# A change to a kernel

A Trainium2 kernel in raw Bass. Each change is traced through the code before it is run; then its result is given, and at the end why.

## The inputs

From the reference program:

~~~python
kernel_name = 'mk_decoder_postln_d2_seqx_r8_4c7071'
~~~

The reference program's inputs, by name, type and shape:

~~~text
x: float32 [8, 256, 128]
ctx_1024: float32 [8, 512, 128]
mask_BxS2_ff1: float32 [8, 512]
L0_attn_w_qkv: float32 [384, 128]
L0_attn_w_proj: float32 [128, 128]
L0_attn_b_proj: float32 [128]
L0_attn_rel_bias: float32 [257, 16]
L0_xattn_cos: float32 [512, 32]
L0_xattn_sin: float32 [512, 32]
L0_xattn_ln_lat_g: float32 [128]
L0_xattn_ln_lat_b: float32 [128]
L0_xattn_ln_ctx_g: float32 [128]
L0_xattn_ln_ctx_b: float32 [128]
L0_xattn_Wq: float32 [128, 1024]
L0_xattn_Wkv: float32 [128, 2048]
L0_xattn_Wo: float32 [1024, 128]
L0_xattn_bo: float32 [128]
L0_ffn_weight: float32 [128, 128]
L0_ffn_ln_gamma: float32 [128]
L0_ffn_ln_beta: float32 [128]
L1_attn_Wi: float32 [128, 128]
L1_attn_bi: float32 [128]
L1_attn_Ws: float32 [128, 128]
L1_attn_bs: float32 [128]
L1_attn_Wo: float32 [128, 128]
L1_attn_bo: float32 [128]
L1_attn_A: float32 [128, 128]
L1_attn_B: float32 [128, 128]
L1_attn_C: float32 [128, 128]
L1_xattn_wq: float32 [128, 128]
L1_xattn_wk: float32 [128, 128]
L1_xattn_wv: float32 [128, 128]
L1_xattn_ln_gamma: float32 [128]
L1_xattn_ln_beta: float32 [128]
L1_xattn_dense_w: float32 [128, 128]
L1_xattn_dense_b: float32 [128]
L1_ffn_weight: float32 [128, 128]
L1_ffn_bias: float32 [128]
~~~

## The kernel

This version passes the check below. Parts that the changes do not touch are left out, as marked.

~~~python
from collections import namedtuple
from contextlib import ExitStack
import numpy as np
import concourse.bass as bass
from concourse import mybir
F32 = mybir.dt.float32
F32R = mybir.dt.float32r
BF16 = mybir.dt.bfloat16
U32 = mybir.dt.uint32
ALU = mybir.AluOpType
ACT = mybir.ActivationFunctionType
AX_X = mybir.AxisListType.X
B, T, D = 8, 256, 128
S = 512
P = 128
QT = T // P
KB = S // P
NT = B * QT
H = 16
# ... lines 20 to 23 left out
DH = 64
HALF = DH // 2
# ... lines 26 to 37 left out
EPS_LN = 1e-5
# ... lines 39 to 45 left out
S_EXP = (range(10, 14), range(14, 19), range(19, 24), range(24, 29))
# ... lines 47 to 79 left out
def number_jobs():
    jobs, queries_done, keys_done, done, bank, last_of_bank = {}, [], [], {"act": 0, "dve": 0}, None, {}
    def add(key, kind, target, second):
# ... lines 83 to 102 left out
SELF_NORMS = 3
UNITS = 2 * PAIRS
HALVES = 2 * PAIRS
Z_FIRST = 512
# ... lines 107 to 109 left out
WINDOWS = T // WINDOW_STEPS
# ... lines 111 to 116 left out
        self.eng, self.sem, self.k = eng, sem, 0
    def link(self, instruction):
        self.k += 1
        instruction.then_inc(self.sem, 1)
        self.eng.wait_ge(self.sem, self.k)
def rows(ap, parts, offset, dims):
    return bass.AP(tensor=ap.tensor, offset=ap.offset + offset, ap=[list(parts)] + [list(d) for d in dims])
def decoder(nc, a, out):
    with ExitStack() as ctx:
        def sb(name, shape, dt=F32):
            return ctx.enter_context(nc.sbuf_tensor(name, shape, dt))
        def sem(name):
            return ctx.enter_context(nc.semaphore(name))
# ... lines 130 to 139 left out
        minus_half = sb("minus_half", [P, 8])
        minus_one = sb("minus_one", [P, 4])
        epsilons = sb("epsilons", [P, 3, 8])
# ... lines 143 to 180 left out
        row_rec = sb("row_rec", [P, QT, H, HD])
        rec_t = sb("rec_t", [P, T])
        xbp = sb("xbp", [P, QT, D])
        x1 = sb("x1", [P, QT, D])
        pt = sb("pt", [P, 2, 512])
        o0 = sb("o0", [P, T])
        ctx_t = sb("ctx_t", [P, S])
        cn = sb("cn", [P, KB, D])
        cn_raw = ctx_t
# ... lines 190 to 199 stand in the diff
        keep_pair = sb("keep_pair", [P, B, KB, 2])
        y = sb("y", [P, QT, D])
        lat = sb("lat", [P, QT, D])
        lat_raw = x_t
        lat_s = sb("lat_s", [P, 2, 2, T], F32R)
        k_cos = sb("k_cos", [P, S])
        k_sin = sb("k_sin", [P, S])
        kr = sb("kr", [P, 2, S])
        qh = sb("qh", [P, 2, T])
# ... lines 209 to 212 left out
        on = sb("on", [P, PAIRS, T])
        x2 = sb("x2", [P, NT, D])
# ... lines 215 to 220 left out
        x5 = prob1[:, 8:16, :].rearrange("p k (t d) -> p (k t) d", d=D)
# ... lines 222 to 227 left out
        f_all = v[:, :, :, :].rearrange("p g k c -> p (g k c)").rearrange("p (t d) -> p t d", d=D)
        x4 = f_all
        x4_rows = bias_mask[:, :, :].rearrange("p h c -> p (h c)")[:, 0:WINDOWS * D].rearrange("p (t d) -> p t d", d=D)
# ... lines 231 to 235 left out
        small = sb("small", [P, 16])
        den = sb("den", [P, H])
        (F_MAX, F_SUM, F_ALL, BETA, INV_BETA, F_INV, F_SCALE, Q_DOWN, Q_MAX, Q_SCALE, Q_INV) = (
# ... lines 239 to 241 left out
        peak = sb("peak", [P, 5])
        tail_bias = sb("tail_bias", [P, 8])
        scaled = prob0[:, :, :]
        scaled_down = prob[:, 1, :, :].rearrange("p k (t d) -> p (k t) d", d=D)
        level = f_all
# ... lines 247 to 286 left out
        dense_rstd = sem("dense_rstd")
        dense_normed = sem("dense_normed")
        dense_ready = sem("dense_ready")
        x5_ready = sem("x5_ready")
        x5_var = sem("x5_var")
        x5_rstd = sem("x5_rstd")
        x5_last = sem("x5_last")
        w_top_ready = sem("w_top_ready")
        w_top_full = sem("w_top_full")
        q_scale_ready = sem("q_scale_ready")
        scaled_ready = sem("scaled_ready")
        red_ready = sem("red_ready")
        ident16_ready = sem("ident16_ready")
# ... lines 300 to 305 stand in the diff
        weights_in = sem("weights_in")
        ctx_cols_in = sem("ctx_cols_in")
        scratch_out = sem("scratch_out")
        bias_in = sem("bias_in")
        x_in = sem("x_in")
        ctx_in = sem("ctx_in")
        a_full = sem("a_full")
        a_free = sem("a_free")
        d_full = sem("d_full")
        d_free = sem("d_free")
        var_ready = sem("var_ready")
        rstd_ready = sem("rstd_ready")
# ... lines 318 to 357 left out
        out_done = sem("out_done")
# ... lines 359 to 372 left out
        def _(sp):
            loads = {first_in: 0, weights_in: 0, ctx_cols_in: 0}
            def load(dst, src, slow=False, signal=weights_in):
                loads[signal] += 1
                sp.dma_start(dst, src, allow_slow_non_contiguous=slow).then_inc(signal, 16)
# ... lines 378 to 389 left out
            sp.dma_start(xb[:, :, :], a["x"][0].rearrange("(k p) d -> p k d", p=P)).then_inc(x_in, 16)
            sp.dma_start(cb[:, :, :], a["ctx_1024"][0].rearrange("(k p) d -> p k d", p=P)).then_inc(ctx_in, 16)
# ... lines 392 to 396 left out
            sp.wait_ge(d_free, 2)
            sp.dma_start(scratch, rel_row).then_inc(scratch_out, 16)
            row("L1_xattn_ln_gamma", l1_g)
            row("L1_xattn_ln_beta", l1_b)
            sp.wait_ge(scratch_out, 16)
            sp.dma_start(bias_mask[:, :, :], rows(scratch, (1, P), 0, [(SCRATCH, H), (1, BAND)])).then_inc(bias_in, 16)
# ... lines 403 to 418 left out
            def load_next(b, src):
                sp.wait_ge(a_free, n(b, ACT_JOBS, SETUP_A + A_X + 1))
                sp.wait_ge(xbp_ready, n(b, 1, 1))
                sp.dma_start(xb[:, :, :], a["x"][src].rearrange("(k p) d -> p k d", p=P)).then_inc(x_in, 16)
                sp.wait_ge(a_free, n(b, ACT_JOBS, SETUP_A + A_CTX + 1))
                sp.wait_ge(cn_ready, n(b, 1, 1))
                sp.dma_start(cb[:, :, :], a["ctx_1024"][src].rearrange("(k p) d -> p k d", p=P)).then_inc(ctx_in, 16)
            for b in range(1, B):
                load_next(b - 1, b)
            sp.wait_ge(y_full, B - 1)
            for k, name in ((M_WI, "L1_attn_Wi"), (M_WS, "L1_attn_Ws"), (M_WO, "L1_attn_Wo"), (M_A, "L1_attn_A"),
                            (M_B, "L1_attn_B"), (M_C, "L1_attn_C"), (M_FFN0, "L0_ffn_weight"),
                            (M_FFN1, "L1_ffn_weight")):
                sp.dma_start(mats[:, k, :], a[name]).then_inc(mats_in, 16)
            x4_of_batch = x4_dram.rearrange("k (i b) d -> b k i d", b=B)
            for k in range(1, WINDOWS + 2):
                if k - 1 < WINDOWS:
                    sp.wait_ge(x4_ready, k)
                    sp.dma_start(x4_dram[k - 1], x4[:, k - 1, :]).then_inc(x4_out, 16)
                if k >= 2:
                    w = k - 2
                    sp.wait_ge(att_ready, w + 1)
                    sp.dma_start(att_dram[w], att[:, w, :]).then_inc(att_out, 16)
                    sp.wait_ge(att_out, 16 * (w + 1))
                    sp.wait_ge(mixed_in, 16 * w)
                    sp.dma_start(mixed[:, w, :].rearrange("p (i e) -> p i e", e=HD),
                                 rows(att_dram, (HD, P), w * P * D, [(B * D, WINDOW_STEPS), (1, HD)]),
                                 allow_slow_non_contiguous=True).then_inc(mixed_in, 16)
                if k - 1 < WINDOWS:
# ... lines 448 to 457 stand in the diff
            link = chain.link
            g = nc.gpsimd
            g.memset(ones[:, :], 1.0)
            g.memset(minus_half[:, :], -0.5)
            g.memset(minus_one[:, :], -1.0)
            for k, eps in enumerate(EPSILONS):
                g.memset(epsilons[:, k, :], eps)
            g.memset(ident[:, :], 0.0)
            g.memset(head_mask[:, :], 1.0)
# ... lines 467 to 477 left out
            g.tensor_tensor(mask_of_8[:, :], head_mask[:, 0:H // 2], head_mask[:, H // 2:H],
                            ALU.add).then_inc(mask_ready, 1)
            pool.wait_ge(mask_ready, 1)
            def rstd_of(before, k, count, eps, half=0, ready=var_ready, done=rstd_ready):
                tiles = slice(4 * half, 4 * half + count)
                pool.wait_ge(ready, before + k + 1)
                link(g.tensor_tensor(var_eps[:, tiles], mv[:, tiles, 1],
                                     epsilons[:, EPSILONS.index(eps), tiles], ALU.add))
                g.tensor_tensor(rstd[:, tiles], var_eps[:, tiles], minus_half[:, tiles],
                                ALU.pow).then_inc(done, 1)
            def scale_and_bias(before):
                scale, bias = act_scale[:, 0, :], act_bias[:, :]
                pool.wait_ge(var_ready, before + 1)
                link(g.tensor_tensor(var_eps[:, 4:8], mv[:, 4:8, 1], epsilons[:, 0, 4:8], ALU.add))
                link(g.tensor_tensor(scale, var_eps[:, 4:8], minus_half[:, 4:8], ALU.pow))
                link(g.tensor_tensor(bias, mv[:, 4:8, 0], scale, ALU.mult))
                g.tensor_tensor(bias, bias, minus_one[:, :], ALU.mult).then_inc(rstd_ready, 1)
            def self_attention(b, slot, norms, after=True):
                if slot == S_X:
# ... lines 497 to 499 left out
                    g.tensor_tensor(xbp[:, :, :], xb[:, :, :], b_proj[:, :].unsqueeze(1).broadcast_to([P, QT, D]),
                                    ALU.add).then_inc(xbp_ready, 1)
                if slot == S_CTX:
                    scale_and_bias(norms)
                if slot in S_KV_SCALE:
                    half = S_KV_SCALE.index(slot)
                    scale = act_scale[:, 1 + half, :]
                    if half == 0:
                        if b == 0:
                            pool.wait_ge(weights_in, 16 * SETUP_LOADS)
                            g.tensor_tensor(kv_factor[:, :, :, 1], keep[:, :, :], keep[:, :, :], ALU.mult)
                            g.tensor_copy(keep_pair[:, :, :, 0], keep[:, :, :])
                            link(g.tensor_tensor(keep_pair[:, :, :, 1], keep[:, :, :], keep[:, :, :], ALU.mult))
# ... lines 513 to 516 left out
                    link(g.tensor_tensor(var_eps[:, 4:8], mv[:, 4:8, 1], epsilons[:, EPSILONS.index(1e-6), 4:8], ALU.add))
                    link(g.tensor_tensor(scale, var_eps[:, 4:8], minus_half[:, 4:8], ALU.pow))
                    g.tensor_tensor(scale, scale,
                                    kv_factor[:, b, 2 * half:2 * half + 2, :].rearrange("p k t -> p (k t)"),
                                    ALU.mult).then_inc(kv_scale_ready, 1)
                if slot in S_AFFINE:
# ... lines 523 to 525 left out
                    row, op = (l1_g, ALU.mult) if first else (l1_b, ALU.add)
# ... lines 527 to 531 left out
                if slot == S_PROJ:
                    rstd_of(norms, 1, QT, EPS_LN)
                if slot == S_X1:
                    rstd_of(norms, 2, QT, EPS_LN)
                    pool.wait_ge(x1_ready, n(b, 1, 1))
                    x2_b = x2[:, bass.ds(b * QT, QT), :]
                    g.tensor_tensor(x2_b, x1[:, :, :], b_wo[:, :].unsqueeze(1).broadcast_to([P, QT, D]),
                                    ALU.add).then_inc(x1p_ready, 1)
            def rotate(key):
                pool.wait_ge(p_free["dve"], KEYS_DONE[key])
                g.tensor_tensor(kr[:, key % 2, :], k_cos[:, :], k_sin[:, :], ALU.add).then_inc(kr_ready, 1)
# ... lines 543 to 547 left out
            def batch(b, last=False):
                for p in range(PAIRS):
                    pair = n(b, PAIRS, p)
                    def slots(lo, hi):
                        for i in range(lo, hi if not last else lo):
# ... lines 553 to 558 left out
                    link(g.tensor_tensor(psum[:, p % 2, :], pp[:, 0, :], pp[:, 1, :], ALU.add))
                    pool.wait_ge(clamped, 2 * pair + 2)
                    link(g.tensor_tensor(psum[:, p % 2, :], psum[:, p % 2, :], pp[:, 2, :], ALU.add))
                    slots(2, 4)
                    g.tensor_tensor(psum[:, p % 2, :], psum[:, p % 2, :], pp[:, 3, :],
                                    ALU.add).then_inc(psum_ready, 1)
# ... lines 565 to 567 left out
                    if p == 0 and b >= 1:
                        rstd_of(b - 1, 0, QT, EPS_LN, ready=y_var_ready, done=y_rstd_ready)
# ... lines 570 to 573 left out
            rstd_of(B - 1, 0, QT, EPS_LN, ready=y_var_ready, done=y_rstd_ready)
# ... lines 575 to 578 left out
            for k in range(4):
                rstd_of(norms, k, 4, 1e-3, half=k % 2)
            for k in range(4):
                rstd_of(norms + 4, k, 4, EPS_LN, half=k % 2)
            def rstd_of_window(at, eps, var, done, count):
                pool.wait_ge(var, count)
                link(g.tensor_tensor(var_eps[:, at:at + 1], mv[:, at, 1:2], epsilons[:, EPSILONS.index(eps), 0:1],
                                     ALU.add))
                g.tensor_tensor(rstd[:, at:at + 1], var_eps[:, at:at + 1], minus_half[:, 0:1],
                                ALU.pow).then_inc(done, 1)
            def scale_dense(k):
                rstd_of_window(W_DENSE, 1e-6, dense_var, dense_rstd, k + 1)
            def finish_dense(k):
                pool.wait_ge(dense_normed, k + 1)
                link(g.tensor_tensor(mixed[:, k, :], mixed[:, k, :], l1_g[:, :], ALU.mult))
                g.tensor_tensor(mixed[:, k, :], mixed[:, k, :], l1_b[:, :], ALU.add).then_inc(dense_ready, 1)
            for k in range(1, WINDOWS + 1):
                rstd_of_window(W_X4, EPS_LN, x4_var, x4_rstd, k)
# ... lines 597 to 599 left out
                if k >= 4:
                    finish_dense(k - 4)
            def add_bias(k):
                part = slice(4 * k, 4 * k + 4)
                pool.wait_ge(x5_ready, k + 1)
                if k == 3:
                    pool.wait_ge(x5_last, 1)
                g.tensor_tensor(x2[:, part, :], x5[:, part, :], b_ffn[:, :].unsqueeze(1).broadcast_to([P, 4, D]),
                                ALU.add).then_inc(x5b_ready, 1)
            late = norms + 8
            def affine_of(k, count=4):
                at = slice(4 * (k % 2), 4 * (k % 2) + count)
                pool.wait_ge(var_ready, late + k + 1)
                if 2 <= k < 6:
                    pool.wait_ge(x5_ready, k - 1)
                if k >= 6:
                    pool.wait_ge(out_ready, k - 5)
                link(g.tensor_tensor(var_eps[:, at], mv[:, at, 1], epsilons[:, 0, at], ALU.add))
                link(g.tensor_tensor(rstd[:, at], var_eps[:, at], minus_half[:, at], ALU.pow))
                link(g.tensor_tensor(tail_bias[:, at], mv[:, at, 0], rstd[:, at], ALU.mult))
                g.tensor_tensor(tail_bias[:, at], tail_bias[:, at], minus_one[:, 0:count], ALU.mult).then_inc(rstd_ready, 1)
            affine_of(0)
            scale_dense(13)
# ... lines 623 to 639 stand in the diff
            act.wait_ge(mask_ready, 1)
            act.wait_ge(a_full, 1)
            s.activation(sin_t[:, :], bank_a[:, :], ACT.Identity, scale=sign[:, 0:1]).then_inc(a_free, 1)
            def evacuate(b, job, dst, src, free=True, **kw):
                act.wait_ge(a_full, n(b, ACT_JOBS, SETUP_A + job + 1))
                i = s.activation(dst, src, ACT.Identity, **kw)
                if free:
                    i.then_inc(a_free, 1)
            def apply_norm(norms):
                act.wait_ge(rstd_ready, norms + 1)
                for i in range(KB):
                    last = s.activation(cn[:, i, :], cb[:, i, :], ACT.Identity, scale=act_scale[:, 0, i:i + 1],
                                        bias=act_bias[:, i:i + 1])
                return last
            def self_attention(b, slot, norms):
                if slot == S_CTX_NORM:
                    apply_norm(norms).then_inc(cn_ready, 1)
                if slot in S_KV_OUT:
# ... lines 658 to 661 left out
                    for i in range(4):
                        dst = (k1[:, 2 * half + i // 2, :], v1[:, 2 * half + i // 2, 0:D])[i % 2]
                        last = s.activation(dst, bank_d[:, i * D:(i + 1) * D], ACT.Identity,
                                            scale=act_scale[:, 1 + half, i:i + 1])
# ... lines 666 to 673 left out
                if slot in S_MASKED:
# ... lines 675 to 677 left out
                    for jj in HEAD_PAIRS[at:at + 2]:
                        s.activation(km[:, jj, :], k0[:, :], ACT.Identity,
                                     scale=mask_of_8[:, jj:jj + 1]).then_inc(km_ready, 1)
                for j in range(G):
                    if slot in S_EXP[j]:
                        i, count = S_EXP[j].index(slot), len(S_EXP[j])
# ... lines 684 to 686 left out
                        for qt, g in heads[i * 8 // count:(i + 1) * 8 // count]:
# ... lines 688 to 691 left out
                        if i == count - 1:
# ... lines 693 to 698 left out
                if slot == S_LAT:
                    by_feature = dict(scale=cols[:, LAT_G:LAT_G + 1], bias=cols[:, LAT_B:LAT_B + 1])
                    evacuate(b, A_LAT, lat_raw[:, :], bank_a[:, 0:T], free=False, **by_feature)
                    s.activation(lat_s[:, b % 2, 0, :], bank_a[:, 0:T], ACT.Identity, **by_feature).then_inc(a_free, 1)
                if slot == S_CN:
                    if b == 0:
                        act.wait_ge(ctx_cols_in, 16 * 2)
                    by_feature = dict(scale=cols[:, CTX_G:CTX_G + 1], bias=cols[:, CTX_B:CTX_B + 1])
                    evacuate(b, A_CN, cn_raw[:, :], bank_a[:, :], free=False, **by_feature)
                    s.activation(cn_s[:, b % 2, 0, :], bank_a[:, :], ACT.Identity, **by_feature).then_inc(a_free, 1)
            def values(job, half):
                act.wait_ge(p_full, job.full)
                s.activation(v[:, job.target % 2, 2 * half:2 * half + 2, :],
                             prep_bank[job.bank].rearrange("p (k c) -> p k c", k=2),
                             ACT.Identity).then_inc(p_free["act"], 1)
            def queries(job):
                act.wait_ge(p_full, job.full)
                s.activation(qh[:, job.target % 2, :], prep_bank[job.bank][:, 0:T],
                             ACT.Identity).then_inc(p_free["act"], 1)
            def split_weights():
# ... lines 719 to 725 left out
                s.activation(wv_s[:, 0, :], wkv_nat[:, INNER:2 * INNER], ACT.Identity).then_inc(weights_high, 1)
# ... lines 727 to 733 left out
            def batch(b, last=False):
                for p in range(PAIRS):
                    pair = n(b, PAIRS, p)
                    def exps(u):
# ... lines 738 to 740 left out
                        s.activation(prob[:, p % 2, 2 * u:2 * u + 2, :].rearrange("p k (h q) -> p h k q", h=2),
                                     sc[:, 0:2, :].rearrange("p h (k q) -> p h k q", k=2), ACT.Exp,
                                     scale=DH ** -0.5).then_inc(exp_done, 1)
                    def slots(lo, hi):
                        for i in range(lo, hi if not last else lo):
# ... lines 746 to 769 left out
            def late(job, dst, src, **kw):
                act.wait_ge(ta_full, job)
                s.activation(dst, src, ACT.Identity, **kw).then_inc(ta_free, 1)
            late(1, tail[:, 0:3, :].rearrange("p k d -> p (k d)"), bank_a[:, 0:3 * D])
            for k in range(4):
                late(2 + k, f_t[:, 512 * k:512 * k + 512], bank_a[:, :], scale=cols[:, FFN_G:FFN_G + 1],
                     bias=cols[:, FFN_B:FFN_B + 1])
            for k in range(4):
                late(6 + k, x3_t.rearrange("p (t b) -> p b t", b=B)[:, 2 * k:2 * k + 2, :],
# ... lines 779 to 784 left out
            def copies(k, i):
                if i == 6 and 0 <= k - 2 < WINDOWS:
                    act.wait_ge(att_t_full, k - 1)
                    s.activation(att_t, ob[:, 0:P], ACT.Identity).then_inc(att_t_ready, 1)
                if i == 8 and 0 <= k - 1 < WINDOWS:
                    act.wait_ge(x4_t_full, k)
                    s.activation(x4_t, bank_a[:, 0:P], ACT.Identity).then_inc(x4_t_ready, 1)
                if i == 12 and 0 <= k - 3 < WINDOWS:
                    act.wait_ge(mixed_t_full, k - 2)
                    s.activation(mixed_t, bank_a[:, 0:P], ACT.Identity).then_inc(mixed_t_ready, 1)
# ... lines 795 to 798 left out
            def apply_affine(k, dst, src, count, ready):
                act.wait_ge(rstd_ready, late_norms + k + 1)
                for i in range(count):
                    at = 4 * (k % 2) + i
                    last = s.activation(dst[:, i, :], src[:, i, :], ACT.Identity, scale=rstd[:, at:at + 1],
                                        bias=tail_bias[:, at:at + 1])
                last.then_inc(ready, 1)
            def normalize_x5(k, count=4):
                part = slice(4 * k, 4 * k + count)
                apply_affine(k, x5[:, part, :], x4_rows[:, part, :], count, x5_ready)
            def scale_x5(k):
                part = slice(4 * k, 4 * k + 4)
# ... lines 811 to 817 stand in the diff
                act.wait_ge(ta_full, 10 + k)
                s.activation(q8_t[:, :], bank_a[:, 0:256].bitcast(BF16), ACT.Identity).then_inc(ta_free, 1)
            def normalize_last(k):
                part = slice(4 * k, 4 * k + 4)
                apply_affine(4 + k, f_all[:, part, :], x2[:, part, :], 4, out_ready)
            for i in (6, 8, 12):
                copies(WINDOWS, i)
            copies(WINDOWS + 1, 6)
            normalize_x5(0)
            copies(WINDOWS + 1, 12)
# ... lines 828 to 846 stand in the diff
            link = chain.link
            w = nc.vector
            for block_row in range(4):
                lo = HALF * block_row
                w.memset(sign[lo:lo + HALF, :], 1.0 if block_row % 2 == 1 else -1.0)
            dve.wait_ge(first_in, 16 * FIRST_LOADS)
            for t in range(2):
                w.tensor_copy(trig_rep[:, t], trig_nat[:, t].unsqueeze(2).broadcast_to([P, KB, 4, HALF]))
            w.memset(rel_row, MASKED).then_inc(trig_ready, 1)
# ... lines 856 to 863 left out
            for half in range(2):
                w.bn_stats(stats[:, half, :], w_l1kv[:, half * D:(half + 1) * D])
            link(w.memset(stats[:, 2, 0:1], 0.0))
            for half in range(2):
                w.bn_aggr(mv[:, half, :], stats[:, half, :])
            link(w.memset(stats[:, 2, 0:1], 0.0))
            for half in range(2):
                tile = w_l1kv[:, half * D:(half + 1) * D]
                last = w.tensor_scalar(tile, tile, mv[:, half, 0:1], None, ALU.subtract)
            last.then_inc(kv_centred, 1)
            def band_of(h, count):
                band = bias_mask[:, h, 0:count]
                return bass.AP(tensor=band.tensor, offset=band.offset + count - 1, ap=[list(band.ap[0]), [-1, count]])
            def measure(tiles, half=0, ready=var_ready):
                for i, tile in enumerate(tiles):
                    last = w.bn_stats(stats[:, 4 * half + i, :], tile)
                link(last)
                for i in range(len(tiles)):
                    last = w.bn_aggr(mv[:, 4 * half + i, :], stats[:, 4 * half + i, :])
                last.then_inc(ready, 1)
            def statistics(before, k, tiles):
                measure(tiles)
                dve.wait_ge(rstd_ready, before + k + 1)
            def normalize(dsts, tiles, half=0):
                for i, (dst, tile) in enumerate(zip(dsts, tiles)):
                    at = 4 * half + i
                    last = w.tensor_scalar(dst, tile, mv[:, at, 0:1], rstd[:, at:at + 1], ALU.subtract, ALU.mult)
                return last
            def in_turns(count, first_part, second_part):
                for k in range(count + 1):
                    if k < count:
# ... lines 895 to 899 left out
            def tiles_of(t, count):
                return [t[:, i, :] for i in range(count)]
            def self_attention(b, slot, norms):
                if slot == S_CTX:
# ... lines 904 to 906 left out
                    measure(tiles_of(cb, KB), 1)
                if slot == S_Q:
                    bank_ready(b, D_Q)
                    w.tensor_scalar(q0[:, :], bank_d[:, 0:T], HD ** -0.5, None, ALU.mult).then_inc(d_free, 1)
                if slot == S_V:
                    bank_ready(b, D_V)
                    for t in range(QT):
                        last = w.tensor_tensor(vm[:, t],
                                               bank_d2[:, t * D:(t + 1) * D].unsqueeze(1).broadcast_to([P, G, D]),
                                               quad_mask[:, :, :], ALU.mult)
                    last.then_inc(d_free, 1)
                if slot in S_SCORE:
                    at = S_SCORE.index(slot)
                    bank_ready(b, D_SCORE + at)
                    for h, bank in ((HEAD_PAIRS[at], bank_d), (HEAD_PAIRS[at] + H // 2, bank_d2)):
                        g, j = divmod(h, G)
                        w.tensor_tensor_reduce(prob0[:, h, :], bank[:, 0:P], band_of(h, P), 1.0, 0.0, ALU.add, ALU.max,
                                               row_max[:, 0, j, g:g + 1])
                        last = w.tensor_tensor_reduce(prob1[:, h, WINDOW:T], bank[:, P:P + BAND], band_of(h, BAND),
                                                      1.0, 0.0, ALU.add, ALU.max, row_max[:, 1, j, g:g + 1])
                    last.then_inc(d_free, 1)
                    if at % 2 == 1:
                        dve.wait_ge(d_free, n(b, DVE_JOBS, SETUP_D + D_SCORE + at + 1))
                        w.tensor_scalar(neg_max[:, :, j, :], row_max[:, :, j, :], -1.0, None,
                                        ALU.mult).then_inc(neg_ready, 1)
# ... lines 932 to 937 left out
                if slot == S_RELU:
                    dve.wait_ge(kv_ready, n(b, 1, 1))
                    w.tensor_scalar(k1[:, :, :], k1[:, :, :], 0.0, 1e-6, ALU.max, ALU.add).then_inc(k1_ready, 1)
# ... lines 941 to 946 left out
                if slot == S_DIVIDE:
                    dve.wait_ge(o0_full, n(b, 1, 1))
                    dve.wait_ge(a_free, n(b, ACT_JOBS, SETUP_A + A_REC + 1))
                    w.tensor_tensor(o0[:, :], o0_bank[:, 0:T], rec_t[:, :], ALU.mult).then_inc(o0_ready, 1)
                if slot == S_PROJ:
                    bank_ready(b, D_PROJ)
                    dve.wait_ge(xbp_ready, n(b, 1, 1))
                    w.tensor_tensor(y[:, :, :],
                                    bank_d[:, 0:QT * D].rearrange("p (q d) -> p q d", q=QT), xbp[:, :, :],
                                    ALU.add).then_inc(d_free, 1)
                    dve.wait_ge(d_free, n(b, DVE_JOBS, SETUP_D + D_PROJ + 1))
                    measure(tiles_of(y, QT))
                if slot == S_X1:
                    dve.wait_ge(rstd_ready, norms + 2)
                    normalize(tiles_of(x1, QT), tiles_of(y, QT)).then_inc(x1_ready, 1)
                    dve.wait_ge(x1_ready, n(b, 1, 1))
                    measure(tiles_of(x1, QT))
                if slot == S_LATN:
                    dve.wait_ge(rstd_ready, norms + 3)
                    normalize(tiles_of(lat, QT), tiles_of(x1, QT)).then_inc(lat_ready, 1)
                if slot == S_KV_SUM:
# ... lines 968 to 970 left out
                    w.scalar_tensor_tensor(out=kv_sums[:, b, 0:D], in0=l1_b[:, :], scalar=kv_sums[:, b, D + 1:D + 2],
                                           in1=kv_sums[:, b, 0:D], op0=ALU.mult, op1=ALU.add).then_inc(d_free, 1)
                if slot == S_LAT:
                    dve.wait_ge(a_free, n(b, ACT_JOBS, SETUP_A + A_LAT + 1))
                    w.tensor_tensor(lat_s[:, b % 2, 1, :], lat_raw[:, :], lat_s[:, b % 2, 0, :].bitcast(F32),
                                    ALU.subtract).then_inc(lat_split, 1)
                if slot == S_CN:
                    dve.wait_ge(a_free, n(b, ACT_JOBS, SETUP_A + A_CN + 1))
                    w.tensor_tensor(cn_s[:, b % 2, 1, :], cn_raw[:, :], cn_s[:, b % 2, 0, :].bitcast(F32),
                                    ALU.subtract).then_inc(cn_split, 1)
            def keys(job, key, part):
                dve.wait_ge(p_full, job.full)
                bank = prep_bank[job.bank][:, :]
                if part == "a":
                    if key >= 1:
                        dve.wait_ge(kr_ready, key)
                    w.tensor_tensor(k_cos[:, :], bank, cos_t[:, :], ALU.mult).then_inc(p_free["dve"], 1)
                else:
                    w.tensor_tensor(k_sin[:, :], bank, sin_t[:, :], ALU.mult).then_inc(p_free["dve"], 1)
            def split_weights():
# ... lines 991 to 998 left out
                w.tensor_tensor(wv_s[:, 1, :], wkv_nat[:, INNER:2 * INNER], wv_s[:, 0, :].bitcast(F32),
                                ALU.subtract).then_inc(weights_split, 1)
# ... lines 1001 to 1010 left out
            def attended(pair):
# ... lines 1012 to 1019 left out
                w.tensor_tensor(on[:, p, :], bank[:, 0:T], o_rec[:, :], ALU.mult).then_inc(on_ready, 1)
            def add_output(b):
                dve.wait_ge(x1p_ready, b + 1)
                dve.wait_ge(y_full, b + 1)
                w.tensor_tensor(y[:, :, :], ob[:, 0:QT * D].rearrange("p (q d) -> p q d", q=QT),
                                x2[:, b * QT:(b + 1) * QT, :], ALU.add).then_inc(y_free, 1)
                dve.wait_ge(y_free, b + 1)
                measure(tiles_of(y, QT), 0, y_var_ready)
            def normalize_output(b):
# ... lines 1029 to 1031 left out
                w.tensor_copy(x2[:, b * QT:(b + 1) * QT, :], x1[:, :, :]).then_inc(x2_ready, 1)
# ... lines 1033 to 1075 left out
            def normalize_f(k):
                dve.wait_ge(rstd_ready, base_norms + k + 1)
                normalize(f_tiles(f_all, k), f_tiles(x2, k), k % 2).then_inc(f_ready, 1)
# ... lines 1079 to 1081 left out
            w.tensor_reduce(cell(F_SUM), mats[:, M_FFN0, :], AX_X, ALU.add,
                            apply_absolute_value=True).then_inc(red_ready, 1)
            dve.wait_ge(td_full, 1)
            w.tensor_scalar(cell(BETA), bank_d[:, 0:1], 1.0 / (D * D), None, ALU.mult).then_inc(td_free, 1)
# ... lines 1086 to 1099 left out
            for k in range(4):
                dve.wait_ge(ta_free, 2 + k)
                last = w.tensor_reduce(cell(F_MAX + k), f_t[:, 512 * k:512 * k + 512], AX_X, ALU.max,
                                       apply_absolute_value=True)
            link(last)
            w.tensor_reduce(cell(Q_MAX), cell(F_MAX, 4), AX_X, ALU.max).then_inc(red_ready, 1)
            dve.wait_ge(td_full, 4)
            w.tensor_reduce(diag2[0:1, 0:1], bank_d[0:1, 0:P], AX_X, ALU.max).then_inc(td_free, 1)
# ... lines 1108 to 1112 left out
            for k in range(4):
                part = f_t[:, 512 * k:512 * k + 512]
                link(w.tensor_scalar(part, part, QB, cell(F_INV), ALU.mult, ALU.mult))
                limit = float(np.float32(QB - 1e-5))
                w.tensor_scalar(part, part, -limit, limit, ALU.max, ALU.min).then_inc(f_quantized, 1)
            pre3 = (t4, k_cos[:, :].rearrange("p (t d) -> p t d", d=D))
            def add_product(k):
                dve.wait_ge(td_full, 6 + k)
                w.scalar_tensor_tensor(out=pre3[k % 2], in0=bank_d[:, :].rearrange("p (t d) -> p t d", d=D),
                                       scalar=cell(F_SCALE), in1=x2[:, 4 * k:4 * k + 4, :], op0=ALU.mult,
                                       op1=ALU.add).then_inc(td_free, 1)
                dve.wait_ge(td_free, 6 + k)
                measure(tiles_of(pre3[k % 2], 4), k % 2)
            def normalize_x3(k):
                if k >= 1:
                    dve.wait_ge(ta_full, 5 + k)
                dve.wait_ge(rstd_ready, base_norms + 4 + k + 1)
                normalize(tiles_of(t4b, 4), tiles_of(pre3[k % 2], 4), k % 2).then_inc(x3_ready, 1)
# ... lines 1131 to 1133 left out
            w.tensor_tensor(kvm.rearrange("p b (h d) -> p b h d", d=HD),
                            kv_sums[:, 0:B, 0:D].rearrange("p b (h d) -> p b h d", d=HD), hm,
                            ALU.mult).then_inc(kvm_ready, 1)
            def measure_window(at, tile, ready):
                link(w.bn_stats(stats[:, at, :], tile))
                w.bn_aggr(mv[:, at, :], stats[:, at, :]).then_inc(ready, 1)
            def normalize_window(at, dst, tile):
                return w.tensor_scalar(dst, tile, mv[:, at, 0:1], rstd[:, at:at + 1], ALU.subtract, ALU.mult)
            def rectify_queries(k):
# ... lines 1143 to 1145 left out
                link(w.tensor_scalar(q1_t, bank_a[:, 0:P], cols[:, L1_G:L1_G + 1], cols[:, L1_B:L1_B + 1], ALU.mult,
                                     ALU.add))
                link(w.tensor_scalar(q1_t, q1_t, 0.0, 1e-6, ALU.max, ALU.add))
                key_sums = kv_sums[:, :, D].unsqueeze(1).broadcast_to([P, WINDOW_STEPS, B])
                w.tensor_tensor(k_weighed.rearrange("p (i b) -> p i b", b=B), q1_t.rearrange("p (i b) -> p i b", b=B),
                                key_sums, ALU.mult).then_inc(q1_ready, 1)
            def divide_attended(k):
                dve.wait_ge(att_full, k + 1)
                link(w.tensor_scalar(den[:, :], ob[:, P:P + H], 1e-6, None, ALU.add))
                link(w.reciprocal(den[:, :], den[:, :]))
                w.tensor_tensor(att[:, k, :].rearrange("p (h e) -> p h e", e=HD),
                                ob[:, 0:P].rearrange("p (h e) -> p h e", e=HD),
                                den[:, :].unsqueeze(2).broadcast_to([P, H, HD]), ALU.mult).then_inc(att_ready, 1)
# ... lines 1159 to 1161 left out
            def normalize_dense(k):
                dve.wait_ge(dense_rstd, k + 1)
                normalize_window(W_DENSE, mixed[:, k, :], bank_d2[:, 0:D]).then_inc(dense_normed, 1)
            def round8(dst, src, lev, scale):
                link(w.tensor_scalar(src, src, scale, None, ALU.mult))
                link(w.tensor_scalar(lev.bitcast(U32), src.bitcast(U32), 0x7F800000, None, ALU.bitwise_and))
                link(w.tensor_scalar(lev, lev, FP8_MIN_NORMAL, FP8_ROUND, ALU.max, ALU.mult))
                link(w.tensor_tensor(src, src, lev, ALU.add))
                return w.tensor_tensor(dst, src, lev, ALU.subtract)
            w.tensor_reduce(w_top[:, :], mats[:, M_FFN1, :], AX_X, ALU.max,
                            apply_absolute_value=True).then_inc(w_top_ready, 1)
            dve.wait_ge(w_top_full, 1)
            w.tensor_reduce(diag2[0:1, 1:2], ob[0:1, 0:P], AX_X, ALU.max).then_inc(w_top_ready, 1)
            dve.wait_ge(w_top_full, 2)
            link(w.tensor_scalar(cell(Q_SCALE + 1), ob[:, P:P + 1], 1e-12, None, ALU.max))
            link(w.reciprocal(cell(Q_SCALE + 1), cell(Q_SCALE + 1)))
            link(w.tensor_scalar(cell(Q_SCALE + 1), cell(Q_SCALE + 1), FP8_MAX, None, ALU.mult))
            round8(w8[:, 0, :], mats[:, M_FFN1, :], w_round, cell(Q_SCALE + 1)).then_inc(w_top_ready, 1)
            for k in range(1, WINDOWS + 1):
# ... lines 1181 to 1192 left out
                if k >= 4:
                    normalize_dense(k - 4)
# ... lines 1195 to 1199 left out
            late = B * SELF_NORMS + 8
            def add_rows(k, count=4):
                part = slice(4 * k, 4 * k + count)
                if k == 0:
                    dve.wait_ge(x4_rows_in, 16 * WINDOWS)
                if k >= 2:
                    dve.wait_ge(rstd_ready, late + k - 1)
                dve.wait_ge(dense_ready, 4 * k + count)
                link(w.tensor_tensor(x4_rows[:, part, :], x4_rows[:, part, :], mixed[:, part, :], ALU.add))
                measure(tiles_of(x4_rows[:, part, :], count), k % 2)
            def find_peak(k, count=4):
                dve.wait_ge(x5_ready, k + 1)
                return w.tensor_reduce(peak[:, k:k + 1], x5[:, 4 * k:4 * k + count, :], mybir.AxisListType.XY, ALU.max,
                                       apply_absolute_value=True)
            end = WINDOWS - 1
            rectify_queries(end)
            add_rows(0)
            divide_attended(end)
            measure_dense(13)
            add_rows(1)
# ... lines 1220 to 1242 stand in the diff
            w.tensor_reduce(diag2[0:1, 2:3], bank_d[0:1, 0:P], AX_X, ALU.max).then_inc(td_free, 1)
            dve.wait_ge(td_full, job + 1)
            link(w.tensor_scalar(cell(Q_SCALE), bank_d[:, 0:1], 1e-12, None, ALU.max))
            link(w.reciprocal(cell(Q_SCALE), cell(Q_SCALE)))
            w.tensor_scalar(cell(Q_DOWN), cell(Q_SCALE), FP8_MAX / SHIFT, None, ALU.mult)
            w.tensor_scalar(cell(Q_SCALE), cell(Q_SCALE), FP8_MAX, None, ALU.mult).then_inc(q_scale_ready, 1)
            dve.wait_ge(q_scale_ready, 1)
            link(w.tensor_tensor(cell(Q_INV), cell(Q_SCALE), cell(Q_SCALE + 1), ALU.mult))
            link(w.reciprocal(cell(Q_INV), cell(Q_INV)))
            w.tensor_scalar(cell(Q_INV), cell(Q_INV), -SHIFT, None, ALU.mult).then_inc(td_free, 1)
# ... lines 1253 to 1262 stand in the diff
            def add_last(k):
                part = slice(4 * k, 4 * k + 4)
                res = x2[:, part, :]
                if k == 0:
                    dve.wait_ge(td_free, job + 1)
                dve.wait_ge(x5b_ready, k + 1)
                dve.wait_ge(td_full, job + 2 + k)
# ... lines 1270 to 1277 stand in the diff
            quantize(2)
            add_last(1)
# ... lines 1280 to 1285 stand in the diff
            def turn(out_ap, in_ap):
                return nc.tensor.transpose(out_ap, in_ap, ident[0:in_ap.shape[0], 0:in_ap.shape[0]])
            pe.wait_ge(first_in, 16 * FIRST_LOADS)
            pe.wait_ge(consts_made, 1)
            for k in range(4):
                last = turn(bank_d[:, k * P:(k + 1) * P], w_nat[:, k, :])
            last.then_inc(d_full, 1)
            pe.wait_ge(d_free, 1)
            pe.wait_ge(trig_ready, 1)
            turn(bank_d[0:H, 0:WINDOW + 1], rel).then_inc(d_full, 1)
# ... lines 1296 to 1308 left out
            def self_attention(b, slot):
# ... lines 1310 to 1314 left out
                def weigh_values(t):
                    a_job(A_TURN + t + 1)
                    if t == 0 and b >= 1:
                        engine, count = last_o0_job(b - 1)
                        pe.wait_ge(p_free[engine], count)
                    for i, (qt, j, kt, g) in enumerate(jobs[t]):
# ... lines 1321 to 1420 left out
            def prep_of(job):
                if job.before is not None:
                    engine, count = job.before
                    pe.wait_ge(p_free[engine], count)
# ... lines 1425 to 1465 left out
            def values_of(pair):
# ... lines 1467 to 1472 left out
                for kb in range(KB):
                    if kb % 2 == 0:
                        pe.wait_ge(clamped, 2 * pair + kb // 2 + 1)
                    for h in range(2):
                        lo = P * (q % 2) + DH * h
# ... lines 1478 to 1567 left out
            mm(bank_d[:, 0:1], ones[:, :], small[:, F_SUM:F_SUM + 1], start=True, stop=True).then_inc(td_full, 1)
# ... lines 1569 to 1584 left out
            turn(bank_d[0:1, 0:P], small[:, Q_MAX:Q_MAX + 1]).then_inc(td_full, 1)
# ... lines 1586 to 1625 left out
            def z_third(part, third):
                lo = Z_FIRST + P * part
# ... lines 1628 to 1751 left out
            turn(bank_d[0:1, 0:P], small[:, Q_MAX:Q_MAX + 1]).then_inc(td_full, 1)
# ... lines 1753 to 1792 left out
~~~

## The check

Each version is built for the chip and then run in the instruction-level simulator with its race detector on. The run must end, and the outputs must be finite and agree with the reference within bounds. A version can fail by a data race, a semaphore race, a deadlock, NaN or inf, wrong values, a read of memory that it has not written, or a refusal by the build. The simulator fills memory that was never written with NaN and refuses most reads of bytes that still belong to an earlier tile. The race detector takes semaphore waits and drains, with what follows from them, as order. Queue order serves between TensorE's matmuls and transposes, except in the row-tile case below; on another engine it does not order a compute instruction's write after an earlier compute instruction's read, whatever the distance. It also counts as data races, when nothing orders them, two engines on one PSUM bank and 32-partition quadrant, reads included; two matmuls from different row tiles of one tiling mode into one bank and quadrant; and two Pool instructions in which different Q7 cores both read or both write the same 16 partitions, the cores being counted from each operand's start partition. A wait on an engine's compute instruction covers its earlier compute instructions. Most reads of SBUF or PSUM bytes last written under another tensor's name are refused, padding included.

## Change 1, to the kernel above

~~~diff
--- before.py
+++ after.py
@@ -190,10 +190,10 @@
         cn_s = sb("cn_s", [P, 2, 2, S], F32R)
         k1 = sb("k1", [P, KB, D])
         v1 = sb("v1", [P, KB, D + 2])
-        stats = sb("stats", [P, 11, 6])
-        mv = sb("mv", [P, 11, 2])
-        var_eps = sb("var_eps", [P, 11])
-        rstd = sb("rstd", [P, 11])
+        stats = sb("stats", [P, 15, 6])
+        mv = sb("mv", [P, 15, 2])
+        var_eps = sb("var_eps", [P, 15])
+        rstd = sb("rstd", [P, 15])
         act_scale = sb("act_scale", [P, 3, 4])
         act_bias = sb("act_bias", [P, 4])
         kv_factor = sb("kv_factor", [P, B, KB, 2])
@@ -300,6 +300,7 @@
         q8_ready = sem("q8_ready")
         x5b_ready = sem("x5b_ready")
         out_ready = sem("out_ready")
+        last_ready = sem("last_ready")
         consts_made = sem("consts_made")
         mask_ready = sem("mask_ready")
         first_in = sem("first_in")
@@ -448,10 +449,13 @@
                     sp.wait_ge(x4_out, 16 * k)
                     sp.dma_start(x4_rows[k - 1:P:H, :, :], x4_of_batch[:, k - 1]).then_inc(x4_rows_in, 16)
             out_rows = out.rearrange("b (h n) d -> (b h) n d", h=H)
-            for k in range(4):
-                sp.wait_ge(out_ready, k + 1)
-                sp.dma_start(out_rows[:, 4 * k:4 * k + 4, :], f_all[:, 4 * k:4 * k + 4, :]).then_inc(out_done, 16)
-            sp.wait_ge(out_done, 64)
+            for k, part in enumerate((slice(0, 4), slice(4, 8), slice(8, 12), slice(12, 14), slice(14, 16))):
+                if k < 3:
+                    sp.wait_ge(out_ready, k + 1)
+                else:
+                    sp.wait_ge(last_ready, k - 2)
+                sp.dma_start(out_rows[:, part, :], f_all[:, part, :]).then_inc(out_done, 16)
+            sp.wait_ge(out_done, 16 * 5)
         @block.gpsimd
         def _(pool):
             chain = Chain(pool, pool_chain)
@@ -623,17 +627,21 @@
             affine_of(1)
             finish_dense(13)
             scale_dense(14)
+            finish_dense(14)
             affine_of(2)
-            finish_dense(14)
-            add_bias(0)
-            affine_of(3, count=3)
             scale_dense(15)
             rstd_of_window(W_X4, EPS_LN, x5_var, x5_rstd, 1)
-            add_bias(1)
-            add_bias(2)
-            add_bias(3)
+            pool.wait_ge(x5_ready, 2)
+            rstd_of(late, 3, 3, EPS_LN, half=1)
             for k in range(4):
+                add_bias(k)
+            for k in range(3):
                 affine_of(4 + k)
+            for k in range(2):
+                tiles = slice(11 + 2 * k, 13 + 2 * k)
+                pool.wait_ge(var_ready, late + 8 + k)
+                link(g.tensor_tensor(var_eps[:, tiles], mv[:, tiles, 1], epsilons[:, 0, 0:2], ALU.add))
+                g.tensor_tensor(rstd[:, tiles], var_eps[:, tiles], minus_half[:, 0:2], ALU.pow).then_inc(rstd_ready, 1)
         @block.scalar
         def _(act):
             s = nc.scalar
@@ -811,7 +819,8 @@
                 if k == 0:
                     act.wait_ge(q_scale_ready, 1)
                     act.wait_ge(x5_ready, 4)
-                s.activation(scaled[:, part, :], x5[:, part, :], ACT.Identity, scale=small[:, Q_SCALE:Q_SCALE + 1])
+                s.activation(scaled[:, part, :], x5[:, part, :], ACT.Identity,
+                             scale=small[:, Q_SCALE:Q_SCALE + 1]).then_inc(scaled_ready, 1)
                 s.activation(scaled_down[:, part, :], x5[:, part, :], ACT.Identity,
                              scale=small[:, Q_DOWN:Q_DOWN + 1]).then_inc(scaled_ready, 1)
             def copy_q8(k):
@@ -828,19 +837,17 @@
             normalize_x5(1)
             copies(WINDOWS + 2, 12)
             normalize_x5(2)
-            normalize_x5(3, count=3)
             scale_x5(0)
             scale_x5(1)
             copy_q8(0)
             scale_x5(2)
             copy_q8(1)
             scale_x5(3)
+            copy_q8(2)
             normalize_last(0)
-            copy_q8(2)
+            copy_q8(3)
             normalize_last(1)
-            copy_q8(3)
             normalize_last(2)
-            normalize_last(3)
         @block.vector
         def _(dve):
             chain = Chain(dve, dve_chain)
@@ -1220,23 +1227,27 @@
             normalize_dense(13)
             find_peak(0)
             measure_dense(14)
+            dve.wait_ge(dense_rstd, 15)
+            normalize_dense(14)
             add_rows(2)
-            normalize_dense(14)
             find_peak(1)
             w.tensor_tensor(x4_rows[:, end, :], x4_rows[:, end, :], l1_b[:, :], ALU.add)
-            add_rows(3, count=3)
             measure_dense(end)
-            find_peak(2)
             dve.wait_ge(dense_rstd, WINDOWS)
             link(normalize_window(W_DENSE, mixed[:, end, :], bank_d2[:, 0:D]))
             link(w.tensor_tensor(mixed[:, end, :], mixed[:, end, :], l1_g[:, :], ALU.mult))
             link(w.tensor_tensor(x4_rows[:, end, :], x4_rows[:, end, :], mixed[:, end, :], ALU.add))
             measure_window(W_X4, x4_rows[:, end, :], x5_var)
-            find_peak(3, count=3)
+            add_rows(3, count=3)
             dve.wait_ge(x5_rstd, 1)
             normalize_window(W_X4, x5[:, end, :], x4_rows[:, end, :]).then_inc(x5_last, 1)
+            find_peak(2)
             dve.wait_ge(x5_last, 1)
-            link(w.tensor_reduce(peak[:, 4:5], x5[:, end, :], AX_X, ALU.max, apply_absolute_value=True))
+            w.tensor_reduce(peak[:, 4:5], x5[:, end, :], AX_X, ALU.max, apply_absolute_value=True)
+            dve.wait_ge(rstd_ready, late + 4)
+            normalize(tiles_of(x5[:, 12:15, :], 3), tiles_of(x4_rows[:, 12:15, :], 3), 1).then_inc(x5_ready, 1)
+            find_peak(3, count=3)
+            link(w.memset(den[:, 0:1], 0.0))
             w.tensor_reduce(cell(Q_MAX), peak[:, :], AX_X, ALU.max).then_inc(red_ready, 1)
             job = 10
             dve.wait_ge(td_full, job)
@@ -1253,10 +1264,11 @@
             def quantize(k):
                 part = slice(4 * k, 4 * k + 4)
                 lev, low = level[:, part, :], scaled_down[:, part, :]
-                dve.wait_ge(scaled_ready, k + 1)
+                dve.wait_ge(scaled_ready, 2 * k + 1)
                 link(w.tensor_scalar(lev.bitcast(U32), scaled[:, part, :].bitcast(U32), 0x7F800000, 0x00400000,
                                      ALU.bitwise_and, ALU.bitwise_or))
                 smallest = 1.5 * FP8_MIN_NORMAL
+                dve.wait_ge(scaled_ready, 2 * k + 2)
                 link(w.scalar_tensor_tensor(out=low, in0=lev, scalar=smallest, in1=low, op0=ALU.max, op1=ALU.add))
                 w.scalar_tensor_tensor(out=q8[:, part, :], in0=lev, scalar=smallest, in1=low, op0=ALU.max,
                                        op1=ALU.subtract).then_inc(q8_ready, 1)
@@ -1270,8 +1282,9 @@
                 w.scalar_tensor_tensor(out=res, in0=bank_d[:, :].rearrange("p (t d) -> p t d", d=D),
                                        scalar=cell(Q_INV), in1=res, op0=ALU.mult, op1=ALU.add).then_inc(td_free, 1)
                 dve.wait_ge(td_free, job + 2 + k)
-                dve.wait_ge(rstd_ready, late + 3 + k)
-                measure(tiles_of(res, 4), k % 2)
+                if k < 3:
+                    dve.wait_ge(rstd_ready, late + 3 + k)
+                    measure(tiles_of(res, 4), k % 2)
             quantize(0)
             quantize(1)
             add_last(0)
@@ -1280,6 +1293,22 @@
             quantize(3)
             add_last(2)
             add_last(3)
+            def measure_tiles(lo, at):
+                for i in range(2):
+                    last = w.bn_stats(stats[:, at + i, :], x2[:, lo + i, :])
+                link(last)
+                for i in range(2):
+                    last = w.bn_aggr(mv[:, at + i, :], stats[:, at + i, :])
+                last.then_inc(var_ready, 1)
+            measure_tiles(12, 11)
+            measure_tiles(14, 13)
+            for k in range(2):
+                dve.wait_ge(rstd_ready, late + 8 + k)
+                for i in range(2):
+                    at, tile = 11 + 2 * k + i, 12 + 2 * k + i
+                    last = w.tensor_scalar(f_all[:, tile, :], x2[:, tile, :], mv[:, at, 0:1], rstd[:, at:at + 1],
+                                           ALU.subtract, ALU.mult)
+                last.then_inc(last_ready, 1)
         @block.tensor
         def _(pe):
             mm = nc.tensor.matmul
~~~

### Trace

1. The diff in order.
- `stats`, `mv`, `var_eps`, `rstd` grow from 11 to 15 rows; semaphore `last_ready` is new.
- SP: five output DMAs, waiting on `out_ready` 1..3 and `last_ready` 1..2, then `out_done` 80.
- Pool: `finish_dense(14)` moves up; `affine_of(3)` becomes a wait on `x5_ready` 2 plus `rstd_of(late, 3, 3, EPS_LN, half=1)`; `affine_of(7)` becomes two rstd pairs in rows 11..14.
- ACT: `scaled_ready` rises twice per part; `normalize_x5(3)` and `normalize_last(3)` go; `copy_q8(2)` and `copy_q8(3)` move up.
- DVE: tail reordered, normalizes x5[12:15] and f_all[12:16] itself; `quantize` waits are split; `add_last(3)` no longer measures.

2. Sizes. The top new row is 14 of 15. Growth is 4·(6+2+1+1)·4 = 160 bytes per partition. `rstd_of` takes `slice(4, 7)`, inside the 8 columns of `epsilons` and `minus_half`. `affine_of` used `epsilons[:, 0]` as its LN epsilon, so the pairs use the same one. The operands are SBUF tensors of a kind each engine already handles.

3. `var_ready` and `rstd_ready`. DVE `add_rows` 0..3 gives var late+1..4, `add_last` 0..2 gives late+5..7, `measure_tiles` gives late+8, +9. Pool: `affine_of(0..2)` gives rstd late+1..3; `rstd_of(late, 3, ...)` waits var late+3+1 and gives late+4; `affine_of(4..6)` wait late+5..7 and give the same values; the last loop waits late+8+k and gives late+8, +9. ACT's `normalize_last(2)` waits `late_norms + 7`. DVE's last waits are late+8+k. Every count matches.

4. Does `x5_ready` have increments that can change places? ACT gives 1, 2, 3 through `normalize_x5(0..2)`; DVE gives 4. On DVE, `find_peak(2)` waits `x5_ready` 3 before that `normalize(...).then_inc(x5_ready, 1)`. The fourth increment therefore follows the third, and waits for 1..3 can only be met by ACT. No semaphore race here.

5. Would the DVE/Pool order lock? DVE runs `normalize_dense(13)` (dense_rstd 14), `find_peak(0)`, `measure_dense(14)`, then waits dense_rstd 15. Pool runs `affine_of(1)` (var late+2, already given by `add_rows(1)`), `finish_dense(13)`, `scale_dense(14)`, giving 15. DVE then gives dense_normed 15; Pool's `finish_dense(14)` gives dense_ready 15 and waits in `affine_of(2)` for var late+3. DVE's `add_rows(2)` needs only dense_ready 12 and rstd late+1, and gives that. `find_peak(1)` needs ACT's `normalize_x5(1)`, fed by rstd late+2. `measure_dense(end)` feeds `scale_dense(15)`; `measure_window` feeds x5_rstd; `add_rows(3, count=3)` needs dense_ready 15, reached. Pool's x5_ready 2 does not need DVE to advance. Then var late+4 leads to rstd late+4, then x5_ready 4, then `add_bias(3)`. No cycle appears. The PE lines for the dense products are left out; the printed feeds arrive no later relative to them.

6. Reuse of the dense row. `scale_dense(15)` overwrites `rstd[W_DENSE]`, read by `normalize_dense(14)`. Pool's `finish_dense(14)` waits dense_normed 15 first. `measure_dense(end)` overwrites mv that Pool read for window 14; DVE has waited dense_rstd 15. Its own read in `normalize_dense(14)` is followed by the `link` in `add_rows(2)`. All three are ordered.

7. Half 1 of `rstd` and `mv`. ACT reads rstd[4:8] in `normalize_x5(1)`; Pool waits x5_ready 2 before rewriting 4:7. DVE reads rstd[4:7] and mv[4:7] in its new normalize; `affine_of(5)` waits x5_ready 4 before rewriting them. `add_last(1)` rewrites mv[4:8] on DVE, which does not order a write after a read by queue; `find_peak(3)` waits x5_ready 4, DVE's own normalize, in between. `tail_bias[4:7]` is left over from part 1, but its next ACT reader follows `affine_of(5)`. `add_rows(3)` rewrites mv[4:7] only after rstd late+2, Pool's last read for part 1.

8. Does the final peak reduction read stale cells? `find_peak(2)`, the `peak[:, 4:5]` reduction and `find_peak(3)` carry no link. The Trainium skill's VectorE page says DRAIN does not make a same-engine read-after-write safe. But `link(w.memset(den[:, 0:1], 0.0))` completes and is waited for, covering all earlier DVE instructions. `den` was last read in `divide_attended(end)`, with many self-waits since. The hazard is gone.

9. x5 consumers. `scale_x5(0)` waits q_scale_ready 1 and x5_ready 4; q_scale_ready follows DVE's x5[15] write too. The normalize reads x4_rows[12:15], written by the linked add in `add_rows(3)`. Rows 12..14 and 15 together cover the part.

10. `quantize`. ACT's increments are scaled 2k+1, down 2k+2; the waits agree for k=0 (1, 2) and k=3 (7, 8). `lev` reads only `scaled` before the second wait. The printed lines show no other `scaled_ready` waiter, and left-out lines are not assumed to hold one.

11. `copy_q8` earlier on ACT. `copy_q8(2)` needs `quantize(2)`, after `add_last(0)`, which needs rstd late+3 and product 0, not `normalize_last(0)`. `copy_q8(3)` needs `quantize(3)`, after `add_last(1)`, which needs no out_ready. No lock follows. Could q8_t be overwritten before product 1 reads it? Formerly `normalize_last(0)` ahead of `copy_q8(2)` implied only product 0, through `add_last(0)`; product 1 was never implied by ACT. `copy_q8(1)` likewise rests on ta_full 11 alone for product 0. The order must come from PE's issue, which is left out but not altered.

12. The output tail. f_all[12:16] was `level` in `quantize(3)`. After it, `add_last(2)` waits DVE's own td_free, so the later write to f_all is ordered. ACT's writes to parts 0..2 each follow a var increment issued after that part's `quantize`. `measure_tiles(12, 11)` reads x2 after the td_free wait of `add_last(3)`; its bn_stats are linked before bn_aggr; mv is read after rstd late+8, which implies var late+8. Pool's add into var_eps is linked before pow. Each pair's last write raises last_ready; SP waits 1 for rows 12:14 and 2 for 14:16. `affine_of(6)` waits out_ready 1, protecting rstd[0:4] and tail_bias[0:4] from `normalize_last(0)`.

13. Weighing. No fault was met. The riskiest new access is DVE taking over x5[12:15] with a shared x5_ready and half-1 statistics; `find_peak(2)`'s x5_ready 3 wait and `affine_of(5)`'s x5_ready 4 wait close it. The remaining doubt lies in the unprinted PE lines. The forecast is a pass.

Verdict before the run: it passes the check (chance of passing: 88 in 100).

### Result

The version passed the check. It also gave the right result on a Trainium2 chip.

## Why change 1 passed

A near version failed with a semaphore race:

~~~text
SemaphoreRace: DVE (I-6649) increments semaphore 151:out_ready from 3 to 4 and is not ordered after SP (I-286)'s wait for it >= 2, which can be met by Activation (I-3724) (incremented it to 2) and also by this update: on hardware the wait may pass after either.
~~~

From that version to this one:

~~~diff
--- before.py
+++ after.py
@@ -301,4 +301,5 @@
         x5b_ready = sem("x5b_ready")
         out_ready = sem("out_ready")
+        last_ready = sem("last_ready")
         consts_made = sem("consts_made")
         mask_ready = sem("mask_ready")
@@ -450,5 +451,8 @@
             out_rows = out.rearrange("b (h n) d -> (b h) n d", h=H)
             for k, part in enumerate((slice(0, 4), slice(4, 8), slice(8, 12), slice(12, 14), slice(14, 16))):
-                sp.wait_ge(out_ready, k + 1)
+                if k < 3:
+                    sp.wait_ge(out_ready, k + 1)
+                else:
+                    sp.wait_ge(last_ready, k - 2)
                 sp.dma_start(out_rows[:, part, :], f_all[:, part, :]).then_inc(out_done, 16)
             sp.wait_ge(out_done, 16 * 5)
@@ -1305,5 +1309,5 @@
                     last = w.tensor_scalar(f_all[:, tile, :], x2[:, tile, :], mv[:, at, 0:1], rstd[:, at:at + 1],
                                            ALU.subtract, ALU.mult)
-                last.then_inc(out_ready, 1)
+                last.then_inc(last_ready, 1)
         @block.tensor
         def _(pe):
~~~

The place most easily broken is the handover of the last output part from ACT to DVE. In the kernel before the change, ACT's `normalize_last(0)` to `normalize_last(3)` made all four `out_ready` increments. Now ACT makes three and DVE finishes tiles 12 to 15.

DVE's last loop waits only for `rstd_ready` at `late + 8 + k`. Behind that, the only `out_ready` wait is Pool's for 1 in `affine_of(6)`. Nothing holds DVE back until ACT has finished `normalize_last(1)` and `normalize_last(2)`.

The near version ended the loop with `last.then_inc(out_ready, 1)`. The message names that DVE increment, simulated as 3 to 4, and SP's wait for 2. An early DVE increment could satisfy that wait and let SP send `f_all[:, 4:8]` before ACT wrote it.

This version uses `last.then_inc(last_ready, 1)`, and SP waits `sp.wait_ge(last_ready, k - 2)`, that is 1 and 2. ACT alone now supplies `out_ready` 1 to 3 and DVE alone supplies `last_ready`. The rule comes from the message and the check.

`x5_ready` now has two producers, but `find_peak(2)` waits for 3 before DVE's fourth increment.

The trace in hindsight. One clause of step 7 is false: `affine_of(5)` rewrites `rstd[4:8]` but only reads `mv`, which `add_last(1)` rewrites, as the step's next sentence says. The conclusion stands.

Step 12 comes nearest to deciding it: "Each pair's last write raises last_ready; SP waits 1 for rows 12:14 and 2 for 14:16". It recounts correctly, but no step asks whether DVE's increments could have met SP's `out_ready` waits, the risk the near version met. Step 4 asks that question for `x5_ready` and closes it properly. Step 8 rightly closes the peak read with the linked memset.

Step 5 rested on left-out PE lines for the dense products, and step 11 for the reuse of `q8_t`. The simulator pass settles both for the checker; on the chip there is only the correct result reported.

To carry over. When part of an output moves to a second engine, check whether that engine's increment can meet an earlier wait on the shared semaphore. It needs its own semaphore, or it must be ordered after that wait or after the increments that the wait counts.
